# A change to a kernel

A Trainium2 kernel in raw Bass. Each change is traced through the code before it is run; then its result is given, and at the end why.

## The inputs

The reference program's inputs, by name, type and shape:

~~~text
x: float32 [8192, 128]
adj: float32 [8192, 8192]
L0_gnn_gcn_w: float32 [128, 128]
L0_gnn_gcn_b: float32 [128]
L0_gnn_ln_g: float32 [128]
L0_gnn_ln_b: float32 [128]
L0_gnn_w_in: float32 [128, 512]
L0_gnn_conv_w: float32 [256, 4]
L0_gnn_conv_b: float32 [256]
L0_gnn_w_xp: float32 [256, 40]
L0_gnn_w_dt: float32 [8, 256]
L0_gnn_b_dt: float32 [256]
L0_gnn_A_log: float32 [256, 16]
L0_gnn_D_skip: float32 [256]
L0_gnn_w_out: float32 [256, 128]
L0_ffn_W_ih: float32 [512, 128]
L0_ffn_W_hh: float32 [512, 128]
L0_ffn_b_ih: float32 [512]
L0_ffn_b_hh: float32 [512]
L0_ffn_W_lin: float32 [2, 128]
L0_ffn_b_lin: float32 [2]
L0_ffn_fw_att: float32 [1, 128]
L0_ffn_bw_att: float32 [1, 128]
~~~

## The kernel

This version passes the check below. Parts that the changes do not touch are left out, as marked.

~~~python
from contextlib import ExitStack
import numpy as np
import concourse.bass as bass
from concourse import mybir
N = 8192
D = 128
P = 128
CH = 512
NC = N // CH
BLK = N // P
PB = 4
PIECES = BLK // PB
RING = 4
DIRECT = NC - 3
DI = 256
HV = DI // P
DS = 16
TAPS = 4
HALO = TAPS - 1
DR = 8
BC = 2 * DS
XPW = 3 * BC + DR
SEG = 32
WARM = 32
NSEG = N // SEG
SPC = CH // SEG
HS = NSEG // 2
BG = 2
EPS = 1e-5
TOL = 2.0 ** -21
LN_EXP = "natural_log_exp_and_others"
PARTS = 3
WSIZE = dict(gcn=D, w_in=2 * DI, w_xp=HV * XPW, w_dt=DI, w_out=HV * D, w_ih=4 * D, w_hh=4 * D)
WOFF, _o = {}, 0
for _n, _s in WSIZE.items():
    WOFF[_n] = _o
    _o += _s
WTOT = _o
VSIZE = dict(gcn_b=1, ln_g=1, ln_b=1, conv_b=HV, conv_w=HV * TAPS, b_dt=HV, d_skip=HV, fw=1, bw=1,
             a_log=HV * DS, w_lin=2, b_lin=2, og_ih=2, og_hh=2)
VOFF, _o = {}, 0
for _n, _s in VSIZE.items():
    VOFF[_n] = _o
    _o += _s
VTOT = _o
SHARED = [("gcn", 0, "pre"), ("mean", 1, "pre"), ("var", 2, "pre"), ("out", 3, "post"),
# ... lines 47 to 49 left out
PRE_STEPS = sum(s[2] == "pre" for s in SHARED)
POST_STEPS = sum(s[2] == "post" for s in SHARED)
def shared_index(step, k, pre, post):
    if isinstance(k, int):
        before = PRE_STEPS * (min(k, NC + 1) - 1) + POST_STEPS * max(0, k - 3)
    else:
        before = (PRE_STEPS + POST_STEPS) * k - (PRE_STEPS + 3 * POST_STEPS)
    names = [s[0] for s in SHARED if (pre and s[2] == "pre") or (post and s[2] == "post")]
    return before + names.index(step)
def wait(eng, sem, value):
    if not (isinstance(value, int) and value <= 0):
        eng.wait_ge(sem, value)
def build(nc, adj_t, x_rows, x_t, weights, vectors, lstm_bias, out_t):
    F32, BF, I32 = mybir.dt.float32, mybir.dt.bfloat16, mybir.dt.int32
    ALU, ACT, AX = mybir.AluOpType, mybir.ActivationFunctionType, mybir.AxisListType
    x1_dram = nc.dram_tensor("x1_scratch", (NC, P, CH), F32, kind="Internal").ap()
    xl_dram = nc.dram_tensor("xl_scratch", (NC, P, CH), F32, kind="Internal").ap()
    ctx = ExitStack()
    with ctx:
        def sb(name, shape, dt=F32):
            return ctx.enter_context(nc.sbuf_tensor(name, shape, dt))
        def sem(name):
            return ctx.enter_context(nc.semaphore(name))
# ... lines 73 to 75 left out
        ring = sb("ring", [P, RING * PB * CH])
# ... lines 77 to 79 left out
        sel = sb("sel", [PARTS * BC, BC * P], BF)
        mean_w = sb("mean_w", [P, P])
        ones_w = sb("ones_w", [P, P])
        eps = sb("eps", [P, 1])
        a_neg = sb("a_neg", [P, HV * DS])
        negbw = sb("negbw", [P, 1])
        gate_bias = sb("gate_bias", [P, 2])
        bc_parts = [sb(f"bc_parts{i}", [PARTS * BC, CH], BF) for i in range(2)]
        bc_mid = sb("bc_mid", [PARTS * BC, CH], BF)
        hstate = sb("hstate", [P, DS * HV])
        bias_in = sb("bias_in", [PARTS * BC, 2 * P])
        bias_mid = sb("bias_mid", [PARTS * BC, P], BF)
        bias_w = sb("bias_w", [PARTS * BC, P], BF)
        flag = sb("flag", [1, 1], I32)
        WORK = 29 * 1024 + 512
        work = sb("work", [P, WORK])
        at = [0]
        def carve(n):
            a = at[0]
            at[0] += n
            assert at[0] <= WORK, at[0]
            return work[:, a:a + n]
        def halves(ap):
            return ap.rearrange("p (h t) -> p h t", h=HV)
# ... lines 104 to 118 left out
        xt = [carve(CH) for _ in range(2)]
        x1c, xd, psq, prs = (carve(CH) for _ in range(4))
        xlc = carve(CH)
        sq_rows = work[:, 0:16 * D].rearrange("p (b d) -> p b d", d=D)
        stat = work[:, 4096:4096 + 4 * BLK].rearrange("p (k b) -> p k b", k=4)
        at[0] = 0
        fin_all = carve(N)
        inc = [carve(1 + CH) for _ in range(2)]
        wsel = [carve(CH) for _ in range(2)]
        x1f = [carve(CH) for _ in range(2)]
        h2 = [carve(CH) for _ in range(2)]
        at[0] = pre_only
        c_in = carve(NSEG)
        c_st = carve(NSEG)
        sg = [carve(3 * HS) for _ in range(2)]
        tg = [carve(HS) for _ in range(2)]
        fc = [carve(HS) for _ in range(2)]
        ig = [carve(HS) for _ in range(2)]
        tc = [carve(HS) for _ in range(2)]
        diff = carve(2 * (NSEG - 1))
        agree = carve(1)
        alive = carve(1)
        passes = carve(1)
        wlin = carve(P)
        tie = carve(1)
        bw_total = carve(1)
        bias_cols = sel[:, :].rearrange("p (n m) -> p n m", m=P)[:, 0:BG, 0:HS]
        def W(name, lo=0, hi=None):
            o = WOFF[name]
            return w_sb[:, o + lo:o + (WSIZE[name] if hi is None else hi)]
        def V(name, i=0):
            return v_sb[:, VOFF[name] + i:VOFF[name] + i + 1]
        bank = [ctx.enter_context(nc.psum_tensor(f"bank{i}", [P, CH], F32)) for i in range(8)]
# ... lines 152 to 182 left out
        xls_in, lstm_init = sem("xls_in"), sem("lstm_init")
        bias_ready, guess_ready = sem("bias_ready"), sem("guess_ready")
        gates_ready = sem("gates_ready")
        tg_ready, sg_ready, fc_ready, ig_ready = sem("tg_ready"), sem("sg_ready"), sem("fc_ready"), sem("ig_ready")
        so_ready = sem("so_ready")
        cell_ready, tc_ready, hid_ready = sem("cell_ready"), sem("tc_ready"), sem("hid_ready")
        flag_seen = sem("flag_seen")
        agree_ready, agree_sum, flag_ready, check_step = sem("agree_ready"), sem("agree_sum"), sem("flag_ready"), sem("check_step")
        logit_ready, wsel_ready, inc_ready, carry_ready = (sem(n) for n in ("logit_ready", "wsel_ready", "inc_ready", "carry_ready"))
        h2_ready, dbl_ready, fwd_done, bwd_done, total_ready = (sem(n) for n in ("h2_ready", "dbl_ready", "fwd_done", "bwd_done", "total_ready"))
        x1f_in = [sem(f"x1f_in{i}") for i in range(2)]
        ob_ready = [sem(f"ob_ready{i}") for i in range(2)]
        out_done = sem("out_done")
        block = ctx.enter_context(nc.Block())
        def iterations(eng, step):
            def flags(k):
                return k < NC, 1 <= k <= NC, 2 <= k <= NC + 1, 3 <= k <= NC + 2
            for k in range(4):
                step(k, k % 2, *flags(k))
            with eng.Fori(4, NC - 1, 2) as k:
                step(k, 0, True, True, True, True)
                step(k + 1, 1, True, True, True, True)
            for k in range(NC, NC + 3):
                step(k, k % 2, *flags(k))
        def by_chunk(eng, step):
            for c in range(2):
                step(c, c)
            with eng.Fori(2, NC - 1, 2) as c:
                step(c, 0)
                step(c + 1, 1)
        @block.sync
        def _(sp):
            for g in range(4):
                sp.dma_start(xh[:, g * 16 * D:(g + 1) * 16 * D], x_rows[:, g * 16 * D:(g + 1) * 16 * D]).then_inc(x_in[g], 16)
            sp.dma_start(w_sb[:, :], weights).then_inc(consts_in, 16)
            sp.dma_start(v_sb[:, :], vectors).then_inc(consts_in, 16)
            def step(k, par, adj, pre, scan, post):
                if post:
                    wait(sp, x1_stored, 16 * (k - 4))
                    sp.dma_start(xt[1 - par], x_t[k - 3]).then_inc(xt_in[1 - par], 16)
                if adj:
                    for j in range(PIECES):
                        r = j % RING
                        wait(sp, adj_used, PIECES * k + (j - RING + 1))
                        sp.dma_start(ring[:, r * PB * CH:(r + 1) * PB * CH],
                                     adj_t[k, :, j * PB * CH:(j + 1) * PB * CH]).then_inc(adj_in[r], 16)
            iterations(sp, step)
            sp.wait_ge(adj_used, PIECES * NC)
            sp.wait_ge(xl_stored, 16 * DIRECT)
            sp.dma_start(xls[:, 0:DIRECT, :], xl_dram[0:DIRECT].rearrange("c p t -> p c t")).then_inc(xls_in, 16)
            sp.wait_ge(x1_stored, 16 * NC)
            sp.wait_ge(xl_ready, NC)
            def chunk(i, q):
                wait(sp, dbl_ready, i - 1)
                sp.dma_start(x1f[q], x1_dram[i]).then_inc(x1f_in[q], 16)
            by_chunk(sp, chunk)
            for g in range(NC // 2):
                for e in range(2):
                    i = 2 * g + e
                    sp.wait_ge(ob_ready[e], g + 1)
                    sp.dma_start(out_t[i], fin_all[:, i * CH:(i + 1) * CH]).then_inc(out_done, 16)
            sp.wait_ge(out_done, 16 * NC)
        @block.tensor
        def _(pe):
            pe.wait_ge(consts_in, 32)
            pe.wait_ge(consts_ready, 1)
            pe.wait_ge(sel_ready, 4)
            def step(k, par, adj, pre, scan, post):
                cs = k - 2
                def shared_step(name):
                    i = shared_index(name, k, pre, post)
                    wait(pe, shared_read, i)
                    out = shared[:, :]
                    if name == "gcn":
# ... lines 257 to 286 left out
                def spread(bank_, used, ready, row, n, c=cs, q=par):
                    wait(pe, used, DS * c + (n - 1))
                    nc.tensor.matmul(bank_[n % 2][:, :], sel[:, row * P:(row + 1) * P],
                                     bc_parts[q][:, :], start=True, stop=True).then_inc(ready, 1)
                def mid_slot(s):
                    shared_steps(s + 0.5)
                    if scan:
                        spread(c_bank, hc_done, c_ready, DS + s, s)
                    if pre and s == DS - 1:
                        pe.wait_ge(low_ready, k)
                        pe.wait_ge(mid_ready, k)
                        spread(b_bank, dbu_done, b_ready, 0, 0, k - 1, 1 - par)
                def shared_steps(at_slot):
                    for name, slot, stage in SHARED:
                        if slot == at_slot and ((stage == "pre" and pre) or (stage == "post" and post)):
                            shared_step(name)
                for s in range(16):
# ... lines 304 to 307 left out
                    if adj:
                        if s == 0:
                            wait(pe, mixed_copied, k)
                        r = s % RING
                        if not scan:
# ... lines 313 to 325 left out
            pe.wait_ge(bias_ready, 1)
            pe.wait_ge(lstm_init, 2)
            pe.wait_ge(xls_in, 16)
            pe.wait_ge(xl_ready, NC)
            pass_no = pe.alloc_register("pe_pass")
            go_on = pe.alloc_register("pe_go")
            pe.reg_mov(pass_no, 0)
            pe.reg_mov(go_on, 1)
            def input_part(t, tau_par, b):
                g = gates[b][tau_par]
                nc.tensor.matmul(g[:, 0:BG * HS], bias_w[:, :], bias_cols, start=True, stop=False, skip_group_check=True)
                for q in (0, 1, 2, 3):
                    nc.tensor.matmul(g[:, q * HS:(q + 1) * HS], W("w_ih", q * D, (q + 1) * D),
                                     xls[:, b * (NC // 2):(b + 1) * (NC // 2), bass.ds(t * SPC, SPC)],
                                     start=False, stop=False, skip_group_check=True)
            def hidden_part(t, tau_par, b, done):
                g = gates[b][tau_par]
                wait(pe, hid_ready, done)
                for q in (3, 0, 1, 2):
                    last = nc.tensor.matmul(g[:, q * HS:(q + 1) * HS], W("w_hh", q * D, (q + 1) * D),
                                            hs[:, t, b * HS:(b + 1) * HS],
                                            start=False, stop=(q == 2), skip_group_check=True)
                last.then_inc(gates_ready, 1)
            def two_steps(t, pn, done, first, last_pair):
                for e in range(2):
                    for b in range(2):
                        hidden_part(t + e, e, b, 0 if first and e == 0 else done + 2 * (t + e) + (b - 1))
                        if not (last_pair and e == 1):
                            input_part(t + e + 1, 1 - e, b)
            def run_steps(begin, pn, done):
                for b in range(2):
                    input_part(begin, 0, b)
                two_steps(begin, pn, done, True, False)
                with pe.Fori(begin + 2, SEG - 3, 2) as t:
                    two_steps(t, pn, done, False, False)
                two_steps(SEG - 2, pn, done, False, True)
            run_steps(SEG - WARM, 0, -2 * (SEG - WARM))
            pe.wait_ge(guess_ready, 1)
            with pe.While(lambda: pe.snap(go_on)):
                pn = pe.snap(pass_no)
                run_steps(0, pn, 2 * SEG * pn + 2 * WARM)
                pe.wait_ge(agree_ready, pn + 1)
                nc.tensor.matmul(count_ps[:, 0:1], ones_w[:, :], agree, start=True, stop=True).then_inc(agree_sum, 1)
                pe.wait_ge(flag_ready, pn + 1)
                pe.sem_inc(flag_seen, 1)
                pe.reg_load(go_on, flag[0:1, 0:1])
                pe.reg_add(pass_no, pass_no, 1)
            pe.wait_ge(lstm_init, 3)
            def chunk(i, q):
                wait(pe, wsel_ready, i - 1)
                nc.tensor.matmul(l_bank[q][:, :], wlin, hs[:, 1:SEG + 1, bass.ds(i * SPC, SPC)],
                                 start=True, stop=True).then_inc(logit_ready, 1)
            by_chunk(pe, chunk)
        @block.scalar
        def _(act):
# ... lines 381 to 385 left out
            for g in range(4):
# ... lines 387 to 391 left out
                nc.scalar.activation(stat[:, 2, 16 * g:16 * g + 16], stat[:, 1, 16 * g:16 * g + 16], ACT.Ln,
                                     bias=eps[:, :], scale=1.0 / D).then_inc(row_ln, 1)
                act.wait_ge(row_ln, g + 1)
                nc.scalar.activation(stat[:, 3, 16 * g:16 * g + 16], stat[:, 2, 16 * g:16 * g + 16], ACT.Exp,
# ... lines 396 to 399 left out
            def step(k, par, adj, pre, scan, post):
                cs, q = k - 2, 1 - par
                def written(name):
                    act.wait_ge(shared_written, shared_index(name, k, pre, post) + 1)
# ... lines 404 to 461 left out
                def post_part(s):
# ... lines 463 to 466 left out
                    if s == 4:
                        act.wait_ge(shared_read, shared_index("out", k, pre, post) + 1)
                        act.dma_start(x1_dram[k - 3], x1c).then_inc(x1_stored, 16)
                    if s == 5:
                        act.wait_ge(shared_read, shared_index("pmean", k, pre, post) + 1)
                        nc.scalar.activation(psq, xd, ACT.Square).then_inc(psq_ready, 1)
                    if s == 7:
                        written("pvar")
                        nc.scalar.activation(prs, shared[:, :], ACT.Ln, bias=eps[:, :]).then_inc(shared_read, 1)
                        act.wait_ge(shared_read, shared_index("pvar", k, pre, post) + 1)
                        nc.scalar.activation(prs, prs, ACT.Exp, scale=-0.5).then_inc(prstd_ready, 1)
                    if s == 12:
                        if not (isinstance(k, int) and k - 3 >= DIRECT):
                            act.wait_ge(xl_ready, k - 2)
                            act.dma_start(xl_dram[k - 3], xlc).then_inc(xl_stored, 16)
                for s in range(16):
                    if pre and s == 0:
                        act.wait_ge(adj_used, PIECES * k)
                        nc.scalar.activation(m1, mixed[:, :], ACT.Copy).then_inc(mixed_copied, 1)
                    if scan:
                        if s == 0:
                            act.wait_ge(dt_ready, cs + 1)
                        for h in range(HV):
                            wait(act, scan_done, HV * DS * cs + (HV * (s - 1) + h + 1))
                            nc.scalar.activation(da[h][:, :], dt[par][:, h, :], ACT.Exp,
                                                 scale=a_neg[:, h * DS + s:h * DS + s + 1]).then_inc(da_ready, 1)
                    if pre:
                        pre_part(s)
# ... lines 495 to 497 left out
            act.preload_act_table_set("sigmoid_and_others")
            act.wait_ge(lstm_init, 2)
            act.wait_ge(bias_ready, 2)
            pass_no = act.alloc_register("act_pass")
# ... lines 502 to 504 left out
            def run_steps(begin, base):
                with act.Fori(begin, SEG - 1, 2) as t:
                    for e in range(2):
                        for b in range(2):
                            done = base + 2 * t + (2 * e + b + 1)
                            g = gates[b][e]
                            act.wait_ge(gates_ready, done)
                            nc.scalar.activation(tg[b], g[:, 3 * HS:4 * HS], ACT.Tanh, bias=gate_bias[:, 1:2]).then_inc(tg_ready, 1)
                            nc.scalar.activation(sg[b][:, 0:2 * HS], g[:, 0:2 * HS], ACT.Sigmoid).then_inc(sg_ready, 1)
                            nc.scalar.activation(sg[b][:, 2 * HS:3 * HS], g[:, 2 * HS:3 * HS], ACT.Sigmoid,
                                                 bias=gate_bias[:, 0:1]).then_inc(so_ready, 1)
                            act.wait_ge(cell_ready, done)
                            nc.scalar.activation(tc[b], c_st[:, b * HS:(b + 1) * HS], ACT.Tanh).then_inc(tc_ready, 1)
            run_steps(SEG - WARM, -2 * (SEG - WARM))
            with act.While(lambda: act.snap(go_on)):
                pn = act.snap(pass_no)
                run_steps(0, 2 * SEG * pn + 2 * WARM)
                act.wait_ge(flag_ready, pn + 1)
                act.sem_inc(flag_seen, 1)
                act.reg_load(go_on, flag[0:1, 0:1])
                act.reg_add(pass_no, pass_no, 1)
            def chunk(i, q):
                wait(act, dbl_ready, i - 1)
                nc.scalar.activation(h2[q].rearrange("p (s t) -> p t s", s=SPC),
                                     hs[:, 1:SEG + 1, bass.ds(i * SPC, SPC)], ACT.Copy, scale=2.0).then_inc(h2_ready, 1)
            by_chunk(act, chunk)
            act.wait_ge(total_ready, 1)
            act.wait_ge(bwd_done, NC)
            for i in range(0, NC, 2):
                o = fin_all[:, i * CH:(i + 1) * CH]
                nc.scalar.activation(o, o, ACT.Identity, bias=bw_total).then_inc(ob_ready[0], 1)
        @block.gpsimd
        def _(pool):
            nc.gpsimd.memset(sel[:, :], 0.0).then_inc(sel_ready, 1)
            view = sel[:, :].rearrange("p (n m) -> p n m", m=P)
            for g in range(PARTS):
                pool.wait_ge(sel_ready, g + 1)
                nc.gpsimd.affine_select(out=view, in_=view, compare_op=ALU.not_equal, fill=1.0, base=-BC * g,
                                        pattern=[[-1, BC], [0, P]], channel_multiplier=1).then_inc(sel_ready, 1)
            pool.wait_ge(consts_in, 32)
            def step(k, par, adj, pre, scan, post):
                cs, q = k - 2, 1 - par
                def pre_part(s):
                    if s == 12:
                        pool.wait_ge(log_dt, k)
                        pool.wait_ge(rem_dt, k)
                        nc.gpsimd.tensor_tensor(out=wb, in0=wd, in1=wb, op=ALU.subtract).then_inc(sum_dt, 1)
                    if s == 13:
                        pool.wait_ge(sum_dt, k)
                        pool.wait_ge(pos_dt, HV * k)
                        nc.gpsimd.tensor_tensor(out=dt[q], in0=wa, in1=wb, op=ALU.add).then_inc(dt_ready, 1)
                    if s == 14:
                        pool.wait_ge(dt_ready, k)
                        nc.gpsimd.tensor_tensor(out=dtu[q], in0=dt[q], in1=u[q], op=ALU.mult).then_inc(dtu_ready, 1)
                def post_part(s):
                    if s == 0:
                        pool.wait_ge(y_added, (DS - 1) * (k - 2))
                        pool.wait_ge(skip_ready, k - 2)
                        nc.gpsimd.tensor_tensor(out=yv, in0=yv, in1=acc, op=ALU.add).then_inc(y_skip, 1)
                        pool.wait_ge(y_skip, k - 2)
                        nc.gpsimd.tensor_tensor(out=yv, in0=yv, in1=sz[q], op=ALU.mult).then_inc(y_ready, 1)
                    if s == 8:
                        pool.wait_ge(prstd_ready, k - 2)
                        if isinstance(k, int) and k - 3 >= DIRECT:
                            dest = xls[:, k - 3, :]
                            pool.wait_ge(adj_used, PIECES * NC)
                        else:
                            dest = xlc
                            wait(pool, xl_stored, 16 * (k - 3))
                        nc.gpsimd.tensor_tensor(out=dest.rearrange("p (t s) -> p s t", s=SPC),
                                                in0=xd.rearrange("p (s t) -> p s t", s=SPC),
                                                in1=prs.rearrange("p (s t) -> p s t", s=SPC),
                                                op=ALU.mult).then_inc(xl_ready, 1)
                def add(n):
                    pool.wait_ge(hc_done, DS * cs + n + 1)
                    if n > 1:
                        pool.wait_ge(y_added, (DS - 1) * cs + (n - 1))
                    nc.gpsimd.tensor_tensor(out=acc, in0=hc[0] if n == 1 else acc, in1=hc[n % 2],
                                            op=ALU.add).then_inc(y_added, 1)
                for s in range(16):
                    if post and s == 0:
# ... lines 586 to 589 left out
                        pre_part(s)
                    if post and s > 0:
                        post_part(s)
                if scan:
                    add(DS - 1)
            iterations(pool, step)
            pool.wait_ge(lstm_init, 3)
            def chunk(i, q):
                pool.wait_ge(x1f_in[q], 8 * (i - q) + 16)
                pool.wait_ge(h2_ready, i + 1)
                nc.gpsimd.tensor_tensor(out=fin_all[:, bass.ds(i * CH, CH)], in0=h2[q], in1=x1f[q], op=ALU.add).then_inc(dbl_ready, 1)
            by_chunk(pool, chunk)
        @block.vector
        def _(dve):
            nc.vector.memset(mean_w[:, :], 1.0 / D)
            nc.vector.memset(eps[:, :], EPS)
            nc.vector.memset(hstate[:, :], 0.0)
            nc.vector.memset(xc[0][:, :, 0:HALO], 0.0).then_inc(halo_ready, 1)
            nc.vector.memset(ones_w[:, :], 1.0).then_inc(consts_ready, 1)
            for g in range(4):
# ... lines 610 to 612 left out
                def spread(k):
                    return stat[:, k, blk].unsqueeze(2).broadcast_to([P, 16, D])
                nc.vector.reduce_sum(stat[:, 0, blk], xg, axis=AX.X).then_inc(row_sum, 1)
                dve.wait_ge(row_sum, g + 1)
                nc.vector.tensor_scalar(stat[:, 0, blk], stat[:, 0, blk], 1.0 / D, None, ALU.mult).then_inc(row_mean, 1)
                dve.wait_ge(row_mean, g + 1)
                nc.vector.tensor_tensor(out=xg, in0=xg, in1=spread(0), op=ALU.subtract).then_inc(row_centred, 1)
                dve.wait_ge(row_sq, g + 1)
                nc.vector.reduce_sum(stat[:, 1, blk], sq_rows, axis=AX.X).then_inc(row_var, 1)
                dve.wait_ge(row_rstd, g + 1)
                nc.vector.tensor_tensor(out=xg, in0=xg, in1=spread(3), op=ALU.mult).then_inc(xn_ready, 1)
            dve.wait_ge(init_done, 1)
            nc.vector.tensor_scalar(a_neg[:, :], a_neg[:, :], -1.0, None, ALU.mult).then_inc(init_done, 1)
            nc.vector.tensor_scalar(negbw[:, :], V("bw"), -1.0, None, ALU.mult)
            nc.vector.memset(bias_w[:, :], 0.0).then_inc(bias_ready, 1)
            dve.wait_ge(bias_loaded, 48)
            n = [0]
            def link(ins):
                n[0] += 1
                ins.then_inc(check_step, 1)
                dve.wait_ge(check_step, n[0])
            for i in range(2):
                nc.vector.tensor_tensor(out=gate_bias[:, i:i + 1], in0=V("og_ih", i), in1=V("og_hh", i), op=ALU.add)
            full, tail = bias_in[:, 0:P], bias_in[:, P:2 * P]
            for i in range(PARTS):
                r = slice(32 * i, 32 * i + 4)
                link(nc.vector.tensor_tensor(out=full[r], in0=full[r], in1=tail[r], op=ALU.add))
                link(nc.vector.tensor_copy(bias_mid[r, :], full[r]))
                for _ in range(i):
# ... lines 642 to 647 left out
            def step(k, par, adj, pre, scan, post):
                cs, q = k - 2, 1 - par
                def written(name):
                    dve.wait_ge(shared_written, shared_index(name, k, pre, post) + 1)
                def side_part(s):
# ... lines 653 to 655 left out
                    if post and s == 3:
                        written("out")
                        dve.wait_ge(xt_in[q], 8 * (k - 3 - q) + 16)
                        wait(dve, x1_stored, 16 * (k - 3))
                        nc.vector.tensor_tensor(out=x1c, in0=xt[q], in1=shared[:, :], op=ALU.add).then_inc(shared_read, 1)
                    if pre and s == 3:
                        dve.wait_ge(rstd_ready, k)
                        nc.vector.tensor_tensor(out=ht, in0=ht, in1=rs, op=ALU.mult).then_inc(hn_ready, 1)
                    if post and s == 4:
                        written("pmean")
# ... lines 666 to 689 left out
                def both(ap):
                    return ap[:, :].unsqueeze(1).broadcast_to([P, HV, CH])
                def make_dbu(n):
                    dve.wait_ge(b_ready, DS * cs + n + 1)
                    wait(dve, scan_done, HV * (DS * cs + n - 1) if isinstance(cs, int) else HV * DS * cs + HV * (n - 1))
                    nc.vector.tensor_tensor(out=dbu[n % 2], in0=dtu[par], in1=both(b_bank[n % 2]),
                                            op=ALU.mult).then_inc(dbu_done, 1)
                def make_hc(n):
                    dve.wait_ge(c_ready, DS * cs + n + 1)
                    dve.wait_ge(scan_done, HV * DS * cs + HV * (n + 1))
                    wait(dve, y_added, (DS - 1) * cs + (max(n - 2, 1) if n >= 2 else n - 1))
                    nc.vector.tensor_tensor(out=hc[n % 2], in0=hb[n % 2], in1=both(c_bank[n % 2]),
                                            op=ALU.mult).then_inc(hc_done, 1)
                    nc.vector.tensor_copy(hstate[:, HV * n:HV * n + HV], hb[n % 2][:, :, CH - 1]).then_inc(state_saved, 1)
# ... lines 704 to 711 left out
                    nc.vector.tensor_tensor(out=tie, in0=V("b_lin", 0), in1=V("b_lin", 1), op=ALU.subtract)
                    nc.vector.memset(c_st, 0.0).then_inc(lstm_init, 1)
                    dve.wait_ge(lstm_init, 1)
                    nc.vector.tensor_tensor(out=wlin, in0=V("w_lin", 1).broadcast_to([P, P]),
                                            in1=V("w_lin", 0).broadcast_to([P, P]), op=ALU.subtract).then_inc(lstm_init, 1)
# ... lines 717 to 746 left out
            def run_steps(begin, base):
                with dve.Fori(begin, SEG) as t:
                    for b in range(2):
                        seg = slice(b * HS, (b + 1) * HS)
                        done = base + 2 * t + (b + 1)
                        dve.wait_ge(tg_ready, done)
                        dve.wait_ge(sg_ready, done)
                        nc.vector.tensor_tensor(out=fc[b], in0=sg[b][:, HS:2 * HS], in1=c_st[:, seg], op=ALU.mult).then_inc(fc_ready, 1)
                        nc.vector.tensor_tensor(out=ig[b], in0=sg[b][:, 0:HS], in1=tg[b], op=ALU.mult).then_inc(ig_ready, 1)
                        dve.wait_ge(fc_ready, done)
                        dve.wait_ge(ig_ready, done)
                        nc.vector.tensor_tensor(out=c_st[:, seg], in0=fc[b], in1=ig[b], op=ALU.add).then_inc(cell_ready, 1)
                        dve.wait_ge(tc_ready, done)
                        dve.wait_ge(so_ready, done)
                        nc.vector.tensor_tensor(out=hs[:, t + 1, seg], in0=sg[b][:, 2 * HS:3 * HS], in1=tc[b],
                                                op=ALU.mult).then_inc(hid_ready, 1)
            run_steps(SEG - WARM, -2 * (SEG - WARM))
            dve.wait_ge(hid_ready, 2 * WARM)
# ... lines 765 to 769 left out
            with dve.While(lambda: dve.snap(go_on)):
# ... lines 771 to 774 left out
                def then(ins):
                    k[0] += 1
                    ins.then_inc(check_step, 1)
                    dve.wait_ge(check_step, base + k[0])
                dve.wait_ge(hid_ready, 2 * SEG * pn + 2 * (WARM + SEG))
                E = NSEG - 1
# ... lines 781 to 787 left out
                then(nc.vector.tensor_scalar(alive, passes, float(NSEG), None, ALU.is_lt))
                nc.vector.reduce_sum(agree, diff, axis=AX.X).then_inc(agree_ready, 1)
                then(nc.vector.tensor_copy(c_st, c_in))
                dve.wait_ge(agree_sum, pn + 1)
                nc.vector.scalar_tensor_tensor(out=flag[:, :], in0=count_ps[0:1, 0:1], scalar=float(2 * E * P),
                                               in1=alive[0:1, :], op0=ALU.is_lt, op1=ALU.mult).then_inc(flag_ready, 1)
                dve.wait_ge(flag_ready, pn + 1)
                dve.sem_inc(flag_seen, 1)
                dve.reg_load(go_on, flag[0:1, 0:1])
                for _ in range(checks - k[0]):
                    dve.sem_inc(check_step, 1)
                dve.reg_add(pass_no, pass_no, 1)
            dve.sem_inc(lstm_init, 1)
            dve.wait_ge(lstm_init, 3)
            nc.vector.memset(inc[1][:, CH:CH + 1], 0.0).then_inc(carry_ready, 1)
            def chunk(i, q):
                dve.wait_ge(logit_ready, i + 1)
                wait(dve, inc_ready, i - 1)
                nc.vector.scalar_tensor_tensor(
                    out=wsel[q].rearrange("p (s t) -> p t s", s=SPC),
                    in0=l_bank[q][:, :].rearrange("p (t s) -> p t s", s=SPC), scalar=tie,
                    in1=hs[:, 1:SEG + 1, bass.ds(i * SPC, SPC)], op0=ALU.is_gt, op1=ALU.mult).then_inc(wsel_ready, 1)
                dve.wait_ge(carry_ready, i + 1)
                wait(dve, bwd_done, i - 1)
                nc.vector.tensor_copy(inc[q][:, 0:1], inc[1 - q][:, CH:CH + 1])
                dve.wait_ge(wsel_ready, i + 1)
                nc.vector.tensor_tensor_scan(inc[q][:, 1:CH + 1], wsel[q], wsel[q], inc[1 - q][:, CH:CH + 1],
                                             ALU.add, ALU.bypass).then_inc(inc_ready, 1)
                if not (isinstance(i, int) and i == 0):
                    add_backward(i - 1, 1 - q)
                add_forward(i, q)
            def add_forward(i, q):
                o = fin_all[:, bass.ds(i * CH, CH)]
                dve.wait_ge(dbl_ready, i + 1)
                dve.wait_ge(inc_ready, i + 1)
                dve.sem_inc(carry_ready, 1)
                nc.vector.scalar_tensor_tensor(out=o, in0=inc[q][:, 0:CH], scalar=V("fw"), in1=o,
                                               op0=ALU.mult, op1=ALU.add).then_inc(fwd_done, 1)
            def add_backward(i, q):
                o = fin_all[:, bass.ds(i * CH, CH)]
                dve.wait_ge(fwd_done, i + 1)
                nc.vector.scalar_tensor_tensor(out=o, in0=inc[q][:, 1:CH + 1], scalar=negbw[:, :], in1=o,
                                               op0=ALU.mult, op1=ALU.add).then_inc(bwd_done, 1)
            by_chunk(dve, chunk)
            nc.vector.tensor_tensor(out=bw_total, in0=inc[1][:, CH:CH + 1], in1=V("bw"), op=ALU.mult).then_inc(total_ready, 1)
            add_backward(NC - 1, 1)
            dve.wait_ge(total_ready, 1)
            dve.wait_ge(bwd_done, NC)
            for i in range(1, NC, 2):
                o = fin_all[:, i * CH:(i + 1) * CH]
                nc.vector.tensor_scalar(o, o, bw_total, None, ALU.add).then_inc(ob_ready[1], 1)
_INS = ["adj_t", "x_rows", "x_t", "weights", "vectors", "lstm_bias"]
def kernel(**inputs):
    import concourse.bacc as bacc
    from concourse.bass_utils import run_bass_kernel_spmd
    a = {k: np.asarray(v) for k, v in inputs.items()}
    g, f = "L0_gnn_", "L0_ffn_"
    x, adj = a["x"], a["adj"]
    def gate_columns(w):
        w = w.T.reshape(D, 4, D)
        return np.concatenate([w[:, 0], w[:, 1], w[:, 3], w[:, 2]], axis=1)
    def gate_rows(b):
        b = b.reshape(4, D)
        return b[[0, 1, 3, 2]]
    def by_half(v):
        v = v.reshape(HV, P, -1)
        return np.concatenate([v[h] for h in range(HV)], axis=1)
    w_xp = a[g + "w_xp"]
    w_xp = np.concatenate([w_xp[:, DR:]] * PARTS + [w_xp[:, :DR]], axis=1)
    w_dt = np.zeros((P, DI), np.float32)
    w_dt[PARTS * BC:XPW] = a[g + "w_dt"]
    weights = np.concatenate([a[g + "gcn_w"], a[g + "w_in"], by_half(w_xp), w_dt, by_half(a[g + "w_out"]),
                              gate_columns(a[f + "W_ih"]), gate_columns(a[f + "W_hh"])], axis=1)
    def col(v):
        return v.reshape(P, 1)
    vectors = np.concatenate([col(a[g + "gcn_b"]), col(a[g + "ln_g"]), col(a[g + "ln_b"]), by_half(a[g + "conv_b"]),
                              by_half(a[g + "conv_w"]), by_half(a[g + "b_dt"]), by_half(a[g + "D_skip"]),
                              col(a[f + "fw_att"]), col(a[f + "bw_att"]), by_half(a[g + "A_log"]),
                              a[f + "W_lin"].T, np.broadcast_to(a[f + "b_lin"], (P, 2)),
                              gate_rows(a[f + "b_ih"])[2:].T, gate_rows(a[f + "b_hh"])[2:].T], axis=1)
    arrays = dict(
        adj_t=adj.reshape(NC, CH, P, BLK).transpose(0, 2, 3, 1).reshape(NC, P, BLK * CH),
        x_rows=x.reshape(P, BLK * D),
        x_t=x.reshape(NC, CH, D).transpose(0, 2, 1),
        weights=weights, vectors=vectors,
        lstm_bias=np.concatenate([gate_rows(a[f + "b_ih"]), gate_rows(a[f + "b_hh"])], axis=1),
    )
    arrays = {k: np.ascontiguousarray(v) for k, v in arrays.items()}
    nc = bacc.Bacc("TRN2", target_bir_lowering=False, num_devices=1)
    args = [nc.dram_tensor(n, arrays[n].shape, mybir.dt.from_np(arrays[n].dtype), kind="ExternalInput").ap() for n in _INS]
    out = nc.dram_tensor("out_t", (NC, P, CH), mybir.dt.float32, kind="ExternalOutput").ap()
    build(nc, *args, out)
    r = run_bass_kernel_spmd(nc, [arrays], core_ids=[0])
    return np.ascontiguousarray(r.results[0]["out_t"].transpose(0, 2, 1).reshape(N, D))
~~~

## The check

Each version is built for the chip and then run in the instruction-level simulator with its race detector on. The run must end, and the outputs must be finite and agree with the reference within bounds. A version can fail by a data race, a semaphore race, a deadlock, NaN or inf, wrong values, a read of memory that it has not written, or a refusal by the build. The simulator fills memory that was never written with NaN and refuses most reads of bytes that still belong to an earlier tile.

## Change 1, to the kernel above

~~~diff
--- before.py
+++ after.py
@@ -25,7 +25,7 @@
 NSEG = N // SEG
 SPC = CH // SEG
 HS = NSEG // 2
-BG = 2
+BG = 3
 EPS = 1e-5
 TOL = 2.0 ** -21
 LN_EXP = "natural_log_exp_and_others"
@@ -37,7 +37,7 @@
     _o += _s
 WTOT = _o
 VSIZE = dict(gcn_b=1, ln_g=1, ln_b=1, conv_b=HV, conv_w=HV * TAPS, b_dt=HV, d_skip=HV, fw=1, bw=1,
-             a_log=HV * DS, w_lin=2, b_lin=2, og_ih=2, og_hh=2)
+             a_log=HV * DS, w_lin=2, b_lin=2, o_ih=1, o_hh=1)
 VOFF, _o = {}, 0
 for _n, _s in VSIZE.items():
     VOFF[_n] = _o
@@ -83,7 +83,7 @@
         eps = sb("eps", [P, 1])
         a_neg = sb("a_neg", [P, HV * DS])
         negbw = sb("negbw", [P, 1])
-        gate_bias = sb("gate_bias", [P, 2])
+        o_bias = sb("o_bias", [P, 1])
         bc_parts = [sb(f"bc_parts{i}", [PARTS * BC, CH], BF) for i in range(2)]
         bc_mid = sb("bc_mid", [PARTS * BC, CH], BF)
         hstate = sb("hstate", [P, DS * HV])
@@ -122,11 +122,11 @@
         sq_rows = work[:, 0:16 * D].rearrange("p (b d) -> p b d", d=D)
         stat = work[:, 4096:4096 + 4 * BLK].rearrange("p (k b) -> p k b", k=4)
         at[0] = 0
-        fin_all = carve(N)
+        x1_all = carve(N)
         inc = [carve(1 + CH) for _ in range(2)]
         wsel = [carve(CH) for _ in range(2)]
-        x1f = [carve(CH) for _ in range(2)]
         h2 = [carve(CH) for _ in range(2)]
+        inc_bw = [carve(CH) for _ in range(2)]
         at[0] = pre_only
         c_in = carve(NSEG)
         c_st = carve(NSEG)
@@ -142,6 +142,7 @@
         wlin = carve(P)
         tie = carve(1)
         bw_total = carve(1)
+        fin_all = ring[:, 0:N]
         bias_cols = sel[:, :].rearrange("p (n m) -> p n m", m=P)[:, 0:BG, 0:HS]
         def W(name, lo=0, hi=None):
             o = WOFF[name]
@@ -189,9 +190,10 @@
         flag_seen = sem("flag_seen")
         agree_ready, agree_sum, flag_ready, check_step = sem("agree_ready"), sem("agree_sum"), sem("flag_ready"), sem("check_step")
         logit_ready, wsel_ready, inc_ready, carry_ready = (sem(n) for n in ("logit_ready", "wsel_ready", "inc_ready", "carry_ready"))
-        h2_ready, dbl_ready, fwd_done, bwd_done, total_ready = (sem(n) for n in ("h2_ready", "dbl_ready", "fwd_done", "bwd_done", "total_ready"))
-        x1f_in = [sem(f"x1f_in{i}") for i in range(2)]
-        ob_ready = [sem(f"ob_ready{i}") for i in range(2)]
+        inc_set = sem("inc_set")
+        h2_ready, fwd_done, inc_bw_ready, bwd_done, total_ready = (
+            sem(n) for n in ("h2_ready", "fwd_done", "inc_bw_ready", "bwd_done", "total_ready"))
+        x1_in, out_ready = sem("x1_in"), sem("out_ready")
         out_done = sem("out_done")
         block = ctx.enter_context(nc.Block())
         def iterations(eng, step):
@@ -232,15 +234,10 @@
             sp.dma_start(xls[:, 0:DIRECT, :], xl_dram[0:DIRECT].rearrange("c p t -> p c t")).then_inc(xls_in, 16)
             sp.wait_ge(x1_stored, 16 * NC)
             sp.wait_ge(xl_ready, NC)
-            def chunk(i, q):
-                wait(sp, dbl_ready, i - 1)
-                sp.dma_start(x1f[q], x1_dram[i]).then_inc(x1f_in[q], 16)
-            by_chunk(sp, chunk)
-            for g in range(NC // 2):
-                for e in range(2):
-                    i = 2 * g + e
-                    sp.wait_ge(ob_ready[e], g + 1)
-                    sp.dma_start(out_t[i], fin_all[:, i * CH:(i + 1) * CH]).then_inc(out_done, 16)
+            sp.dma_start(x1_all.rearrange("p (c t) -> p c t", c=NC), x1_dram.rearrange("c p t -> p c t")).then_inc(x1_in, 16)
+            for i in range(NC):
+                sp.wait_ge(out_ready, i + 1)
+                sp.dma_start(out_t[i], fin_all[:, i * CH:(i + 1) * CH]).then_inc(out_done, 16)
             sp.wait_ge(out_done, 16 * NC)
         @block.tensor
         def _(pe):
@@ -334,17 +331,17 @@
             def input_part(t, tau_par, b):
                 g = gates[b][tau_par]
                 nc.tensor.matmul(g[:, 0:BG * HS], bias_w[:, :], bias_cols, start=True, stop=False, skip_group_check=True)
-                for q in (0, 1, 2, 3):
+                for q in range(4):
                     nc.tensor.matmul(g[:, q * HS:(q + 1) * HS], W("w_ih", q * D, (q + 1) * D),
                                      xls[:, b * (NC // 2):(b + 1) * (NC // 2), bass.ds(t * SPC, SPC)],
                                      start=False, stop=False, skip_group_check=True)
             def hidden_part(t, tau_par, b, done):
                 g = gates[b][tau_par]
                 wait(pe, hid_ready, done)
-                for q in (3, 0, 1, 2):
+                for q in range(4):
                     last = nc.tensor.matmul(g[:, q * HS:(q + 1) * HS], W("w_hh", q * D, (q + 1) * D),
                                             hs[:, t, b * HS:(b + 1) * HS],
-                                            start=False, stop=(q == 2), skip_group_check=True)
+                                            start=False, stop=(q == 3), skip_group_check=True)
                 last.then_inc(gates_ready, 1)
             def two_steps(t, pn, done, first, last_pair):
                 for e in range(2):
@@ -509,10 +506,10 @@
                             done = base + 2 * t + (2 * e + b + 1)
                             g = gates[b][e]
                             act.wait_ge(gates_ready, done)
-                            nc.scalar.activation(tg[b], g[:, 3 * HS:4 * HS], ACT.Tanh, bias=gate_bias[:, 1:2]).then_inc(tg_ready, 1)
+                            nc.scalar.activation(tg[b], g[:, 2 * HS:3 * HS], ACT.Tanh).then_inc(tg_ready, 1)
                             nc.scalar.activation(sg[b][:, 0:2 * HS], g[:, 0:2 * HS], ACT.Sigmoid).then_inc(sg_ready, 1)
-                            nc.scalar.activation(sg[b][:, 2 * HS:3 * HS], g[:, 2 * HS:3 * HS], ACT.Sigmoid,
-                                                 bias=gate_bias[:, 0:1]).then_inc(so_ready, 1)
+                            nc.scalar.activation(sg[b][:, 2 * HS:3 * HS], g[:, 3 * HS:4 * HS], ACT.Sigmoid,
+                                                 bias=o_bias[:, :]).then_inc(so_ready, 1)
                             act.wait_ge(cell_ready, done)
                             nc.scalar.activation(tc[b], c_st[:, b * HS:(b + 1) * HS], ACT.Tanh).then_inc(tc_ready, 1)
             run_steps(SEG - WARM, -2 * (SEG - WARM))
@@ -523,16 +520,19 @@
                 act.sem_inc(flag_seen, 1)
                 act.reg_load(go_on, flag[0:1, 0:1])
                 act.reg_add(pass_no, pass_no, 1)
+            def scaled_sum(i, q):
+                act.wait_ge(inc_ready, i + 1)
+                wait(act, bwd_done, i - 1)
+                nc.scalar.activation(inc_bw[q], inc[q][:, 1:CH + 1], ACT.Copy, scale=negbw[:, :]).then_inc(inc_bw_ready, 1)
             def chunk(i, q):
-                wait(act, dbl_ready, i - 1)
+                wait(act, fwd_done, i - 1)
                 nc.scalar.activation(h2[q].rearrange("p (s t) -> p t s", s=SPC),
                                      hs[:, 1:SEG + 1, bass.ds(i * SPC, SPC)], ACT.Copy, scale=2.0).then_inc(h2_ready, 1)
+                if not (isinstance(i, int) and i == 0):
+                    scaled_sum(i - 1, 1 - q)
+            act.wait_ge(lstm_init, 3)
             by_chunk(act, chunk)
-            act.wait_ge(total_ready, 1)
-            act.wait_ge(bwd_done, NC)
-            for i in range(0, NC, 2):
-                o = fin_all[:, i * CH:(i + 1) * CH]
-                nc.scalar.activation(o, o, ACT.Identity, bias=bw_total).then_inc(ob_ready[0], 1)
+            scaled_sum(NC - 1, 1)
         @block.gpsimd
         def _(pool):
             nc.gpsimd.memset(sel[:, :], 0.0).then_inc(sel_ready, 1)
@@ -593,11 +593,11 @@
                 if scan:
                     add(DS - 1)
             iterations(pool, step)
-            pool.wait_ge(lstm_init, 3)
             def chunk(i, q):
-                pool.wait_ge(x1f_in[q], 8 * (i - q) + 16)
-                pool.wait_ge(h2_ready, i + 1)
-                nc.gpsimd.tensor_tensor(out=fin_all[:, bass.ds(i * CH, CH)], in0=h2[q], in1=x1f[q], op=ALU.add).then_inc(dbl_ready, 1)
+                o = fin_all[:, bass.ds(i * CH, CH)]
+                pool.wait_ge(fwd_done, i + 1)
+                pool.wait_ge(inc_bw_ready, i + 1)
+                nc.gpsimd.tensor_tensor(out=o, in0=inc_bw[q], in1=o, op=ALU.add).then_inc(bwd_done, 1)
             by_chunk(pool, chunk)
         @block.vector
         def _(dve):
@@ -631,8 +631,7 @@
                 n[0] += 1
                 ins.then_inc(check_step, 1)
                 dve.wait_ge(check_step, n[0])
-            for i in range(2):
-                nc.vector.tensor_tensor(out=gate_bias[:, i:i + 1], in0=V("og_ih", i), in1=V("og_hh", i), op=ALU.add)
+            nc.vector.tensor_tensor(out=o_bias[:, :], in0=V("o_ih"), in1=V("o_hh"), op=ALU.add)
             full, tail = bias_in[:, 0:P], bias_in[:, P:2 * P]
             for i in range(PARTS):
                 r = slice(32 * i, 32 * i + 4)
@@ -798,8 +797,7 @@
                     dve.sem_inc(check_step, 1)
                 dve.reg_add(pass_no, pass_no, 1)
             dve.sem_inc(lstm_init, 1)
-            dve.wait_ge(lstm_init, 3)
-            nc.vector.memset(inc[1][:, CH:CH + 1], 0.0).then_inc(carry_ready, 1)
+            nc.vector.memset(inc[1][:, CH:CH + 1], 0.0).then_inc(inc_set, 1)
             def chunk(i, q):
                 dve.wait_ge(logit_ready, i + 1)
                 wait(dve, inc_ready, i - 1)
@@ -807,35 +805,34 @@
                     out=wsel[q].rearrange("p (s t) -> p t s", s=SPC),
                     in0=l_bank[q][:, :].rearrange("p (t s) -> p t s", s=SPC), scalar=tie,
                     in1=hs[:, 1:SEG + 1, bass.ds(i * SPC, SPC)], op0=ALU.is_gt, op1=ALU.mult).then_inc(wsel_ready, 1)
-                dve.wait_ge(carry_ready, i + 1)
-                wait(dve, bwd_done, i - 1)
-                nc.vector.tensor_copy(inc[q][:, 0:1], inc[1 - q][:, CH:CH + 1])
+                if isinstance(i, int) and i == 0:
+                    dve.wait_ge(inc_set, 1)
+                else:
+                    dve.wait_ge(inc_ready, i)
+                wait(dve, inc_bw_ready, i - 1)
+                wait(dve, fwd_done, i - 1)
+                nc.vector.tensor_copy(inc[q][:, 0:1], inc[1 - q][:, CH:CH + 1]).then_inc(carry_ready, 1)
                 dve.wait_ge(wsel_ready, i + 1)
                 nc.vector.tensor_tensor_scan(inc[q][:, 1:CH + 1], wsel[q], wsel[q], inc[1 - q][:, CH:CH + 1],
                                              ALU.add, ALU.bypass).then_inc(inc_ready, 1)
                 if not (isinstance(i, int) and i == 0):
-                    add_backward(i - 1, 1 - q)
-                add_forward(i, q)
+                    add_forward(i - 1, 1 - q)
             def add_forward(i, q):
-                o = fin_all[:, bass.ds(i * CH, CH)]
-                dve.wait_ge(dbl_ready, i + 1)
-                dve.wait_ge(inc_ready, i + 1)
-                dve.sem_inc(carry_ready, 1)
-                nc.vector.scalar_tensor_tensor(out=o, in0=inc[q][:, 0:CH], scalar=V("fw"), in1=o,
-                                               op0=ALU.mult, op1=ALU.add).then_inc(fwd_done, 1)
-            def add_backward(i, q):
-                o = fin_all[:, bass.ds(i * CH, CH)]
-                dve.wait_ge(fwd_done, i + 1)
-                nc.vector.scalar_tensor_tensor(out=o, in0=inc[q][:, 1:CH + 1], scalar=negbw[:, :], in1=o,
-                                               op0=ALU.mult, op1=ALU.add).then_inc(bwd_done, 1)
+                dve.wait_ge(h2_ready, i + 1)
+                dve.wait_ge(carry_ready, i + 1)
+                nc.vector.scalar_tensor_tensor(out=fin_all[:, bass.ds(i * CH, CH)], in0=inc[q][:, 0:CH], scalar=V("fw"),
+                                               in1=h2[q], op0=ALU.mult, op1=ALU.add).then_inc(fwd_done, 1)
             by_chunk(dve, chunk)
+            add_forward(NC - 1, 1)
+            dve.wait_ge(inc_ready, NC)
             nc.vector.tensor_tensor(out=bw_total, in0=inc[1][:, CH:CH + 1], in1=V("bw"), op=ALU.mult).then_inc(total_ready, 1)
-            add_backward(NC - 1, 1)
             dve.wait_ge(total_ready, 1)
-            dve.wait_ge(bwd_done, NC)
-            for i in range(1, NC, 2):
+            dve.wait_ge(x1_in, 16)
+            for i in range(NC):
                 o = fin_all[:, i * CH:(i + 1) * CH]
-                nc.vector.tensor_scalar(o, o, bw_total, None, ALU.add).then_inc(ob_ready[1], 1)
+                dve.wait_ge(bwd_done, i + 1)
+                nc.vector.scalar_tensor_tensor(out=o, in0=o, scalar=bw_total, in1=x1_all[:, i * CH:(i + 1) * CH],
+                                               op0=ALU.add, op1=ALU.add).then_inc(out_ready, 1)
 _INS = ["adj_t", "x_rows", "x_t", "weights", "vectors", "lstm_bias"]
 def kernel(**inputs):
     import concourse.bacc as bacc
@@ -843,12 +840,8 @@
     a = {k: np.asarray(v) for k, v in inputs.items()}
     g, f = "L0_gnn_", "L0_ffn_"
     x, adj = a["x"], a["adj"]
-    def gate_columns(w):
-        w = w.T.reshape(D, 4, D)
-        return np.concatenate([w[:, 0], w[:, 1], w[:, 3], w[:, 2]], axis=1)
     def gate_rows(b):
-        b = b.reshape(4, D)
-        return b[[0, 1, 3, 2]]
+        return b.reshape(4, D)
     def by_half(v):
         v = v.reshape(HV, P, -1)
         return np.concatenate([v[h] for h in range(HV)], axis=1)
@@ -857,14 +850,14 @@
     w_dt = np.zeros((P, DI), np.float32)
     w_dt[PARTS * BC:XPW] = a[g + "w_dt"]
     weights = np.concatenate([a[g + "gcn_w"], a[g + "w_in"], by_half(w_xp), w_dt, by_half(a[g + "w_out"]),
-                              gate_columns(a[f + "W_ih"]), gate_columns(a[f + "W_hh"])], axis=1)
+                              a[f + "W_ih"].T, a[f + "W_hh"].T], axis=1)
     def col(v):
         return v.reshape(P, 1)
     vectors = np.concatenate([col(a[g + "gcn_b"]), col(a[g + "ln_g"]), col(a[g + "ln_b"]), by_half(a[g + "conv_b"]),
                               by_half(a[g + "conv_w"]), by_half(a[g + "b_dt"]), by_half(a[g + "D_skip"]),
                               col(a[f + "fw_att"]), col(a[f + "bw_att"]), by_half(a[g + "A_log"]),
                               a[f + "W_lin"].T, np.broadcast_to(a[f + "b_lin"], (P, 2)),
-                              gate_rows(a[f + "b_ih"])[2:].T, gate_rows(a[f + "b_hh"])[2:].T], axis=1)
+                              gate_rows(a[f + "b_ih"])[3:].T, gate_rows(a[f + "b_hh"])[3:].T], axis=1)
     arrays = dict(
         adj_t=adj.reshape(NC, CH, P, BLK).transpose(0, 2, 3, 1).reshape(NC, P, BLK * CH),
         x_rows=x.reshape(P, BLK * D),
~~~

### Trace

1. The diff in order.
 - `BG` 2 to 3: width of the bias matmul and of `bias_cols`.
 - `og_ih`/`og_hh` become `o_ih`/`o_hh`, `gate_bias` becomes `o_bias` `[P,1]`.
 - `work` overlay: `x1_all`, `inc`, `wsel`, `h2`, `inc_bw`; `fin_all` moves to `ring`.
 - Semaphores: `dbl_ready`, `x1f_in`, `ob_ready` go; `inc_set`, `inc_bw_ready`, `x1_in`, `out_ready` come.
 - SP: one load of `x1_all`, then stores in order.
 - PE: gate order 0..3, `stop` at q 3.
 - ACT: slices 2 and 3 of `g` swapped, `scaled_sum` added, final adds removed.
 - Pool: `chunk` now does the backward add.
 - DVE: `o_bias`, carry waits, deferred `add_forward`, final add with `x1_all`.
 - Host: gates keep their natural order.

2. Do the gates still match? `W_ih.T` gives columns i, f, g, o. `HS` = 128, so `g[:, 2*HS:3*HS]` is g (Tanh) and `3*HS:4*HS` is o (Sigmoid, with `o_bias`). `sg[b]` slice 2 still holds o, which DVE multiplies by `tc`. The bias matmul covers columns 0:384; `sel` has a one where partition = n + 32*part, so n = 2 picks rows 2, 34 and 66 of `bias_w`. The bias rows are `slice(32*i, 32*i+4)`, so row 2 is loaded. The third gate gets its bias exactly once.

3. PSUM flags: the bias matmul has `start=True` and clears the bank's bits. Columns 384:512 then have clear bits, and the q = 3 input matmul overwrites them, as the Trainium skill's PSUM page states for clear bits; q 0..2 accumulate. The hidden part accumulates over all four, and `gates_ready` comes from the last matmul. 4*128 = 512 fp32 fills one bank. This holds.

4. `vectors`: `gate_rows(...)[3:].T` is `[128,1]`, matching size 1 for each. `o_bias` is written in the same place as `gate_bias` was, ahead of the linked bias work on DVE; ACT waits `bias_ready` 2. The later increment is among lines left out, but the operation keeps its place before the linked chain, whose waits follow it on DVE.

5. Space: old overlay 8192 + 1026 + 1024 + 1024 + 1024 = 12290 elements; new 8192 + 1026 + 1024 + 1024 + 1024 = 12290. No growth. `ring` has 4*4*512 = 8192 columns, equal to `N`.

6. Does `fin_all` in `ring` overwrite something live? `hs` has at least (SEG+1)*NSEG = 8448 columns per its indexing, more than `ring` holds. `xls` may share `ring` (its definition is left out), but it is read only by `input_part`. The first `fin_all` write follows the DVE loop's last `agree_sum` wait, which PE reaches after all its gate matmuls of that pass. Adjacency reads ended by `adj_used` 256. Nothing visible is still live.

7. Does loading `x1_all` during the LSTM hit a live buffer? SP waits `x1_stored` 256 and `xl_ready` 16. The last Pool multiply comes after the last scan, the gating and the normalisation. LSTM temporaries start at `pre_only`; `wlin` lies 2817 columns further, and the old overlay of 12290 was written while `wlin` was in use, so `pre_only` is above 8192. `xls` is written at k = 16 while scans still run, after `adj_used`, so it is not scan storage in the low columns. The load is clear.

8. Could the final pipeline deadlock? DVE chunk 2 needs `inc_ready` 2, `inc_bw_ready` 1, `fwd_done` 1, `logit_ready` 3. `scaled_sum(0)` runs in ACT chunk 1 and needs only `inc_ready` 1. `fwd_done` 1 comes from `add_forward(0)` in DVE chunk 1, with `h2_ready` 1. Chunk 8 needs `inc_bw_ready` 7, from `scaled_sum(6)` in ACT chunk 7, which waits `fwd_done` 6 (DVE chunk 6) and `bwd_done` 5 (Pool chunk 4). Chunk 15 follows the same pattern. No cycle.

9. Reuse of slots: `h2[q]` is rewritten after `fwd_done` i-1, whose i-1 increments include its reader `add_forward(i-2)`. `inc_bw[q]` waits `bwd_done` i-1. `inc[q]` waits `inc_bw_ready` i-1 and `fwd_done` i-1. Carry reads of `inc[1-q]` wait `inc_set` 1 or `inc_ready` i. Pool's first access to `fin_all` waits `fwd_done`, so losing its `lstm_init` wait is covered.

10. Who orders the scan's output before `add_forward`? The new `add_forward(i, q)` waits only `h2_ready` i+1 and `carry_ready` i+1. The removed version had `dve.wait_ge(inc_ready, i + 1)`. `carry_ready` is now incremented by the one-column copy, issued before the scan.
 - First: in chunk 1, `dve.wait_ge(inc_ready, 1)` precedes `add_forward(0)`. Covered.
 - Middle: in chunk 8, `inc_ready` 8 precedes `add_forward(7)`. Covered.
 - Last: chunk 15 waits `inc_ready` 15, copies column 0 (`carry_ready` 16), scans into `inc[1][:, 1:513]` (`inc_ready` 16), then runs `add_forward(14, 0)`. After the loop `add_forward(NC - 1, 1)` reads `inc[1][:, 0:512]`, so columns 1..511 come from scan 15. `dve.wait_ge(inc_ready, NC)` stands one line after it.

11. Does another wait imply `inc_ready` 16? `h2_ready` 16 is ACT chunk 15's copy, behind `fwd_done` 14, that is `add_forward(13)` from DVE chunk 14. `carry_ready` 16 is the copy before the scan. `add_forward(14)` is not waited upon by DVE before the last `add_forward`, nor by ACT before `h2_ready` 16. So no wait before the last `add_forward` implies scan 15's completion. The Trainium skill's Vector engine page says the DRAIN does not make a same-engine read-after-write safe and that such a pair needs a semaphore. It also reports that one intervening operation removed the stale read in its measurement, so values may be right; the pair still has no recorded order.

12. Remaining places: `bw_total` waits `inc_ready` 16 and then `total_ready`; final adds wait `x1_in` 16 and `bwd_done` i+1; stores wait `out_ready` i+1. Algebra: 2h + fw*inc - bw*inc + bw_total + x1, the same sum. `scaled_sum` takes a `[P,1]` scale in SBUF, an operand form the ScalarE page allows.

13. Forecast: the fault met on every schedule is the unordered write and read of `inc[1]` columns 1..511 between the last scan and the last `add_forward`. A race detector that asks for a semaphore between same-engine accesses should report it; the residual doubt is whether the intervening DVE instruction satisfies it.

Verdict before the run: it fails with a data race (chance of passing: 17 in 100).

### Result

The version failed with a data race.

~~~text
RaceCondition: Single-core race (core 0)
READ(work) without proper synchronization with prior op WRITE(work) which is DVE instruction #2127, but this READ is only synchronized with DVE instructions through #2126.
Prior Instruction I-6173 : DVE TensorScalarPtr wait:S[wsel_ready]>=R[DVE_tmp_6155] out=[dt.float32@work_set+8706:[[30208, 128], [1, 512]]] in=[dt.float32@work_set+9730:[[30208, 128], [1, 512]], dt.float32@work_set+8704:[[30208, 128], [1, 1]], dt.float32@work_set+9730:[[30208, 128], [1, 512]]] op0=AluOpType.add reverse0=False op1=AluOpType.bypass reverse1=False apply_transpose=False is_tensor_scalar_addr=False is_scalar_tensor_tensor=True is_tensor_tensor_scan=True negate_second_output=False  update:S[inc_ready]++1
Current Instruction I-6187 : DVE TensorScalarPtr wait:S[carry_ready]>=16 out=[dt.float32@ring_set+7680:[[8192, 128], [1, 512]]] in=[dt.float32@work_set+8705:[[30208, 128], [1, 512]], dt.float32@v_sb_set+17:[[57, 128], [1, 1]], dt.float32@work_set+10754:[[30208, 128], [1, 512]]] op0=AluOpType.mult reverse0=False op1=AluOpType.add reverse1=False apply_transpose=False is_tensor_scalar_addr=False is_scalar_tensor_tensor=True is_tensor_tensor_scan=False negate_second_output=False  update:S[fwd_done]++1
~~~

## Trying a fix

Steps 10 and 11 found this fault. I-6173, DVE #2127, is scan 15 writing `inc[1]` columns 1 to 512 from offset 8706; I-6187 is `add_forward(NC - 1, 1)` reading from 8705. The existing `inc_ready` wait must precede that read and still guard `bw_total`.

~~~diff
--- before.py
+++ after.py
@@ -824,6 +824,6 @@
                                                in1=h2[q], op0=ALU.mult, op1=ALU.add).then_inc(fwd_done, 1)
             by_chunk(dve, chunk)
+            dve.wait_ge(inc_ready, NC)
             add_forward(NC - 1, 1)
-            dve.wait_ge(inc_ready, NC)
             nc.vector.tensor_tensor(out=bw_total, in0=inc[1][:, CH:CH + 1], in1=V("bw"), op=ALU.mult).then_inc(total_ready, 1)
             dve.wait_ge(total_ready, 1)
~~~

`inc_ready` 16 comes from scan 15 itself, so the wait now orders its output before the last `add_forward` and before `bw_total`. Scan 15 needs nothing from that add, so no cycle arises, and no count changes. Earlier chunks already wait for `inc_ready` i. The remaining risk is a second fault in the final ACT and Pool work or the last adds, which the first report may have hidden; their waits match on reading. Chance of passing: 92 in 100.

The patched version passed the check.

The run confirms that the `inc_ready` wait, moved one line up, cures the fault; the patched version was not run on a chip. The last `add_forward` now waits for scan 15, an order it needs, and `bw_total` stays behind the same wait. No part of the change is given up. A wait for `inc_ready` i + 1 inside `add_forward`, where the kernel before the change had it, is another place to mend.

## Why change 1 failed

The rule comes from the message and from the Trainium skill's Vector engine page: same-engine program order does not make a read-after-write safe. Before the change, `add_forward` itself waited for `inc_ready` i + 1. That page also measured one intervening DVE op removing the stale read, and `add_forward(14, 0)` intervenes, so harm on a chip is unclear; not run.

The trace in hindsight. The forecast before the first run was right. Step 10 decided it by noticing that `carry_ready` now comes from the copy before the scan; step 11 excluded an indirect order through `h2_ready` 16. The result settles the doubt of step 13: an intervening DVE instruction does not satisfy the race detector. Steps 4, 6 and 7 leaned partly on left-out lines (the later `bias_ready` increment, the placement of `xls`, the value of `pre_only`); the patched version, which keeps those lines unchanged, passed the simulator.

To carry over. When a same-engine reader is deferred and its semaphore's increment moves to an instruction before the producer, check the call after the loop separately: in-loop waits on the previous chunk do not cover the last one.
